# A change to a kernel

A Trainium2 kernel in raw Bass. Each change is traced through the code before it is run; then its result is given, and at the end why.

## The inputs

From the reference program:

~~~python
kernel_name = 'mk_flamingo_gated_d1_seqx_r4_d0d2cd'
~~~

The reference program's inputs, by name, type and shape:

~~~text
x: float32 [4, 512, 512]
ctx_512: float32 [4, 512, 128]
g_xattn: float32 [1]
g_ffn: float32 [1]
L0_xattn_W: float32 [1, 256]
L0_xattn_b: float32 [1]
L0_ffn_gate_w: float32 [16, 512]
L0_ffn_gate_up_packed: int32 [16, 64, 768]
L0_ffn_gate_up_scales: float32 [16, 4, 768]
L0_ffn_down_packed: int32 [16, 48, 512]
L0_ffn_down_scales: float32 [16, 3, 512]
L0_ffn_shared_gate_up_packed: int32 [64, 768]
L0_ffn_shared_gate_up_scales: float32 [4, 768]
L0_ffn_shared_down_packed: int32 [48, 512]
L0_ffn_shared_down_scales: float32 [3, 512]
~~~

## The kernel

This version passes the check below. Parts that the changes do not touch are left out, as marked.

~~~python
import math
from contextlib import ExitStack
import concourse.bass as bass
from concourse import mybir
F32, F16 = mybir.dt.float32, mybir.dt.float16
I32, U16 = mybir.dt.int32, mybir.dt.uint16
ALU = mybir.AluOpType
ACT = mybir.ActivationFunctionType
AX = mybir.AxisListType.X
P = 128
LN_EPS = 1e-5
P_ASEM = 0.6
# ... lines 13 to 16 left out
W_SCALE = 2.0 ** 8
R_SCALE = 2.0 ** 6
CODE_SCALE = 2.0 ** 14
SPLITTER = 2.0 ** 15 + 1
def gated_xattn_moe(nc, x, ctx_512, g_xattn, g_ffn, xattn_w, xattn_b, gate_w, gu_packed, gu_scales,
                    dn_packed, dn_scales, sh_gu_packed, sh_gu_scales, sh_dn_packed, sh_dn_scales, out):
    B, S, H = x.shape
    D = ctx_512.shape[2]
    E = gu_packed.shape[0]
    GU = gu_packed.shape[2]
    I = GU // 2
    NT = B * S // P
    TB = S // P
    HC = H // P
    IC = I // P
    GR = H // NIB
    G_GU = gu_scales.shape[1]
    RG = P // NIB
    NE = E + 1
    T = B * S
    ROW = H + E
# ... lines 38 to 40 left out
    assert B == 4
    assert T <= 2048
    assert D == P and H // G_GU == P and I // dn_scales.shape[1] == P and 2 * GR == P
    x_t = x.rearrange("b (i p) h -> b p i h", p=P)
    out_t = out[0:T].rearrange("(b i p) h -> b p i h", b=B, p=P)
    ctx_t = ctx_512.rearrange("b (i p) d -> b p i d", p=P)
    gu_s_dram = nc.dram_tensor("gu_scale_halves", (2, NE, G_GU, GU), F16, kind="Internal").ap()
    rows_dram = nc.dram_tensor("token_rows", (T + P, ROW), F32, kind="Internal").ap()
    dn_s_dram = nc.dram_tensor("dn_scale_halves", (2, NE, IC, H), F16, kind="Internal").ap()
    with ExitStack() as ctx:
# ... lines 51 to 54 left out
        def sem(name):
            return ctx.enter_context(nc.semaphore(name))
        X = sb("X", [P, NT, H], F32)
        xT = sb("xT", [P, NT, 2, HC, P], F16)
        wgu = sb("wgu", [P, 2, 2, HC, GU], F16)
        wdn = sb("wdn", [P, 2, 2, IC, H], F16)
        gu_raw = sb("gu_raw", [P, 2, GU], I32)
        dn_raw = sb("dn_raw", [P, 2, IC, H], I32)
        gu_sc = sb("gu_sc", [P, 2, 2, GU], F16)
        dn_sc = sb("dn_sc", [P, 2, 2, IC, H], F16)
        gu_half = sb("gu_half", [P, GU], U16)
        dq_sign = sb("dq_sign", [P, GU], U16)
        dq_mag = sb("dq_mag", [P, GU], U16)
        dq_code = sb("dq_code", [P, GU], F16)
# ... lines 69 to 78 left out
        ctxs = room_a[:, :].rearrange("p (i d) -> p i d", d=D)
        room_b = sb("room_b", [P, B * S], F32)
        ctxT = room_b[:, :].rearrange("p (b s) -> p b s", b=B)
# ... lines 82 to 116 left out
        r_sum = sb("r_sum", [P, NT], F32)
        tick = sb("tick", [P, 1], F32)
        pool_tick = sb("pool_tick", [P, 1], F32)
        cw = sb("cw", [P, NT, E], F32)
# ... lines 121 to 133 stand in the diff
        place = spare.rearrange("p b h -> p (b h)").bitcast(F16).rearrange("p (q i) -> p q i", i=NT)
        xg = room_b[:, 0:2 * ROW].rearrange("p (b n) -> p b n", b=2)
        at = [2 * ROW]
        def in_room_b(shape, dt):
            n = math.prod(shape[1:])
            piece = room_b[:, at[0]:at[0] + n]
            at[0] += n
            assert at[0] <= B * S
# ... lines 142 to 191 left out
        si_ps = (bank[7], bank[6])
        rt_ps = bank[7]
        xT_ps = bank[7].bitcast(F16)
        ld_const = sem("ld_const")
# ... lines 196 to 201 stand in the diff
        pool_const = sem("pool_const")
        ctxT_ps_ready = sem("ctxT_ps_ready")
        ctxT_ready = sem("ctxT_ready")
        wj_ready = sem("wj_ready")
# ... lines 206 to 218 left out
        xT_ready = sem("xT_ready")
# ... lines 220 to 238 left out
        vs = sem("vector_step")
# ... lines 240 to 262 left out
        block = ctx.enter_context(nc.Block())
        def chunk_h(ap, c):
            return ap.rearrange("p (q c) -> p c q", c=HC)[:, c, :]
        def load_expert(sp, gp, dp, buf, n):
# ... lines 267 to 333 stand in the diff
            sp.dma_start(out[T:T + P, :].rearrange("p (a n) -> p a n", a=4),
                         zeros[:, 0:H // 4].unsqueeze(1).broadcast_to([P, 4, H // 4])).then_inc(st_out, 16)
            sp.wait_ge(cw_ready, 1)
            sp.dma_start(rows_dram[0:T, H:ROW].rearrange("(i p) e -> p i e", p=P), cw[:, :, :])\
                .then_inc(st_cw, 16)
            sp.wait_ge(dq_ready, 1)
            load_expert(sp, gu_packed[1], dn_packed[1], 0, 2)
            for b in range(B):
                sp.wait_ge(acc_done, (b + 1) * TB)
                sp.dma_start(out_t[b], X[:, b * TB:(b + 1) * TB, :]).then_inc(st_out, 16)
            sp.wait_ge(dq_ready, 2)
            load_expert(sp, gu_packed[2], dn_packed[2], 1, 3)
            with sp.Fori(1, E // 2 - 1) as h:
                sp.wait_ge(dq_ready, 2 * h + 1)
                load_expert(sp, gu_packed[2 * h + 1], dn_packed[2 * h + 1], 0, 2 * h + 2)
                sp.wait_ge(dq_ready, 2 * h + 2)
                load_expert(sp, gu_packed[2 * h + 2], dn_packed[2 * h + 2], 1, 2 * h + 3)
            sp.wait_ge(dq_ready, E - 1)
            load_expert(sp, gu_packed[E - 1], dn_packed[E - 1], 0, E)
            sp.wait_ge(st_out, 16 * (B + 1))
        @block.gpsimd
        def _(pool):
# ... lines 356 to 363 left out
            for dst, pattern, base, mult in ((token1[:, :], [[P, NT]], 1, 1), (dump_row[:, :], [[0, 1]], DUMP + 1, 1),
                                             (iota_s[:, :], [[1, SLOTS]], 0, 0),
                                             (before_s[:, :], [[16, SLOTS // 2], [16, 2]], 0, 0)):
                nc.gpsimd.iota(dst, pattern, base=base, channel_multiplier=mult,
# ... lines 368 to 376 left out
            def inverse_std(k, b):
                pool.wait_ge(ve_ready[k], b + 1)
                cols = slice(b * TB, (b + 1) * TB)
                nc.gpsimd.tensor_tensor(rstd[:, k, cols], veps[:, k, cols], mhalf[:, cols], ALU.pow).then_inc(rstd_ready[k], 1)
            def scaled_x(b):
                pool.wait_ge(ln_ready, b + 1)
                for i in range(b * TB, (b + 1) * TB):
                    nc.gpsimd.tensor_scalar(X[:, i, :], X[:, i, :], lnA[:, i:i + 1], lnB[:, i:i + 1],
                                            ALU.mult, ALU.add).then_inc(xmix_ready, 1)
            def norm_factors(b):
                pool.wait_ge(rstd_ready[1], b + 1)
                at = slice(b * TB, (b + 1) * TB)
                nc.gpsimd.tensor_scalar(xs2[:, at], rstd[:, 1, at], X_SCALE, None, ALU.mult).then_inc(xs2_ready, 1)
                nc.gpsimd.tensor_scalar(xm2[:, at], rstd[:, 1, at], -X_SCALE, None, ALU.mult).then_inc(xs2_ready, 1)
                pool.wait_ge(xs2_ready, 3 * b + 2)
                nc.gpsimd.tensor_tensor(xm2[:, at], xm2[:, at], mv2[:, at, 0], ALU.mult).then_inc(xs2_ready, 1)
                pool.wait_ge(xs2_ready, 3 * b + 3)
            def low_x(i):
                pool.wait_ge(xn_ready, i + 1)
                pool.wait_ge(xh_ready, i + 1)
                nc.gpsimd.tensor_tensor(xhl[:, i % ROWS_AHEAD, 1, :], xn[:, i % 2, :], xhl[:, i % ROWS_AHEAD, 0, :],
                                        ALU.subtract).then_inc(xl_ready, 1)
            def low_halves_x(b):
                for i in range(b * TB, (b + 1) * TB):
# ... lines 401 to 427 left out
            def hold_wait():
                nc.gpsimd.tensor_tensor(pool_tick[:, :], ones[:, 0:1], ones[:, 0:1], ALU.mult)
            def gather(s, b):
                if not isinstance(s, int) or s >= 2:
# ... lines 432 to 439 left out
            def add(s, b):
                pool.wait_ge(st_out, 16 * (B + 1))
                if not isinstance(s, int) or s >= 2:
# ... lines 443 to 445 left out
                if isinstance(s, int):
# ... lines 447 to 466 left out
            for k in range(-4, 0):
                add(2 * inner + 4 + k, k % 2)
            for b in range(2):
# ... lines 470 to 475 stand in the diff
            a.dma_start(bias[:, :], xattn_b.unsqueeze(0).broadcast_to([P, 1])).then_inc(ld_const, 16)
# ... lines 477 to 482 stand in the diff
                a.wait_ge(ctxT_ps_ready, b + 1)
                nc.scalar.activation(ctxT[:, b, :], tp_ps[b % 2][:, :], ACT.Copy).then_inc(ctxT_ready, 1)
            def scores(b):
                a.wait_ge(sj_ready, b + 1)
                a.wait_ge(si_ready, b + 1)
                for i in range(b * TB, (b + 1) * TB):
                    nc.scalar.activation(sig[:, i, :], sj_ps[b][:, :], ACT.Sigmoid,
                                         bias=si[:, i:i + 1]).then_inc(sig_ready, 1)
            def high_x(i):
                a.wait_ge(xs2_ready, 3 * (i // TB) + 3)
                if i >= ROWS_AHEAD:
                    a.wait_ge(xT_ps_ready, i - ROWS_AHEAD + 1)
                    a.wait_ge(st_rows[i % ROWS_AHEAD], 16 * (i // ROWS_AHEAD))
                nc.scalar.activation(xhl[:, i % ROWS_AHEAD, 0, :], X[:, i, :], ACT.Identity, scale=xs2[:, i:i + 1],
                                     bias=xm2[:, i:i + 1]).then_inc(xh_ready, 1)
                if i >= 2:
                    a.wait_ge(xl_ready, i - 1)
                nc.scalar.activation(xn[:, i % 2, :], X[:, i, :], ACT.Identity, scale=xs2[:, i:i + 1],
                                     bias=xm2[:, i:i + 1]).then_inc(xn_ready, 1)
# ... lines 502 to 524 stand in the diff
            def gate(s, b):
                a.wait_ge(gu_done, s + 1)
                if not isinstance(s, int) or s >= 2:
                    a.wait_ge(act_done, s - 1)
                nc.scalar.activation(sg[:, b, :], g_ps[b][:, 0:I], ACT.Silu,
                                     scale=1.0 / (X_SCALE * W_SCALE)).then_inc(sg_done, 1)
            def high_halves(s, b):
                a.wait_ge(act_done, s + 1)
                if not isinstance(s, int) or s >= 2:
                    a.wait_ge(at_done, s - 1)
                nc.scalar.activation(acth[:, b, 0, :], act[:, b, :], ACT.Copy).then_inc(ah_done, 1)
            def copy_aT(s, b):
                a.wait_ge(at_done, s + 1)
                if not isinstance(s, int) or s >= 2:
                    a.wait_ge(y_done, s - 1)
                nc.scalar.activation(aT[:, b].rearrange("p a c t -> p (a c t)"), at_ps, ACT.Copy).then_inc(aT_done, 1)
            def take_rows(r, b):
                a.wait_ge(xg_ld[b], 8 * (r - b) + 16)
                if not isinstance(r, int) or r >= 2:
# ... lines 544 to 546 left out
                if not isinstance(r, int) or r >= 2:
                    a.wait_ge(gu_done, NT + r - 1)
                nc.scalar.activation(xTs[:, b, :], xT_ps, ACT.Copy).then_inc(xTs_done, 1)
            def take_y(r, b):
                a.wait_ge(y_done, NT + r + 1)
# ... lines 552 to 562 stand in the diff
                    a.wait_ge(lsub_ready, 1)
                    nc.scalar.activation(r_exp[:, :, :], lg[:, :, :], ACT.Exp, scale=1.0 / (X_SCALE * R_SCALE)).then_inc(exp_ready, 1)
                if i == NT - 1:
                    take_rows(0, 0)
                activate(i, i % 2)
                if 4 <= i < NT // 2:
                    high_x(2 * i)
                if i in WITH_X:
                    copy_xT(2 * i - 1)
                if i == 2:
                    for k in range(TB, 2 * TB):
                        high_x(k)
                if 4 <= i < NT // 2:
                    high_x(2 * i + 1)
# ... lines 577 to 582 left out
            def slot(r, b, rows=True):
# ... lines 584 to 586 left out
                activate(NT + r, b)
                if not isinstance(r, int) or r >= 1:
# ... lines 589 to 599 left out
        def _(v):
            count = [0]
            def step(ins, wait=True):
                count[0] += 1
                ins.then_inc(vs, 1)
                if wait:
# ... lines 606 to 618 stand in the diff
            step(nc.vector.tensor_scalar(dn_shift[:, :], dn_shift[:, :], NIB - 1, 2, ALU.bitwise_and,
                                         ALU.logical_shift_left), wait=False)
            def norm_stats(st, agg, k, b):
                tiles = range(b * TB, (b + 1) * TB)
                for i in tiles:
                    step(nc.vector.bn_stats(st[:, i, :], X[:, i, :]), wait=i == tiles[-1])
                for i in tiles:
                    step(nc.vector.bn_aggr(agg[:, i, :], st[:, i, :]), wait=i == tiles[-1])
                nc.vector.tensor_scalar(veps[:, k, b * TB:(b + 1) * TB], agg[:, b * TB:(b + 1) * TB, 1], LN_EPS, None,
                                        ALU.add).then_inc(ve_ready[k], 1)
            def split_gates():
                step(nc.vector.tensor_scalar(gws[:, :], gws[:, :], R_SCALE, None, ALU.mult))
                step(nc.vector.tensor_copy(gw_hl[:, 0, :], gws[:, :]))
                nc.vector.tensor_tensor(gw_hl[:, 1, :], gws[:, :], gw_hl[:, 0, :], ALU.subtract).then_inc(gw_ready, 1)
                v.wait_ge(tg_ready, 1)
                step(nc.vector.tensor_scalar(tg[:, 2:3], tg[:, 0:1], P_ASEM, None, ALU.mult), wait=False)
                step(nc.vector.tensor_scalar(tg[:, 3:4], tg[:, 0:1], 1.0 - P_ASEM, None, ALU.mult), wait=False)
                step(nc.vector.tensor_scalar(shared_w[:, :], tg[:, 1:2], 1.0 / (X_SCALE * W_SCALE), None, ALU.mult))
            def x_factors(b):
                v.wait_ge(rstd_ready[0], b + 1)
                at = slice(b * TB, (b + 1) * TB)
                step(nc.vector.tensor_scalar(lnA[:, at], rstd[:, 0, at], tg[:, 3:4], None, ALU.mult))
                step(nc.vector.tensor_tensor(lnB[:, at], lnA[:, at], mv[:, at, 0], ALU.mult))
                step(nc.vector.tensor_scalar(lnB[:, at], lnB[:, at], -1.0, None, ALU.mult), wait=False)
                nc.vector.tensor_scalar(lnA[:, at], lnA[:, at], 1.0, None, ALU.add).then_inc(ln_ready, 1)
            def attend(b):
                for i in range(b * TB, (b + 1) * TB):
                    v.wait_ge(xmix_ready, i + 1)
                    v.wait_ge(sig_ready, i + 1)
                    nc.vector.scalar_tensor_tensor(X[:, i, :], sig[:, i, :], tg[:, 2:3], X[:, i, :],
                                                   ALU.mult, ALU.add).then_inc(x1_ready, 1)
            def second_stats(b):
                v.wait_ge(x1_ready, (b + 1) * TB)
                norm_stats(stats2, mv2, 1, b)
            def route():
                v.wait_ge(lgh_ready, 1)
                step(nc.vector.tensor_tensor(lg[:, :, :], lg_ps[:, :].rearrange("p (t k e) -> p t k e", k=2, e=E)[:, :, 0, :],
                                             lgh[:, :, :], ALU.add))
                for i in range(NT):
                    step(nc.vector.max(top8[:, i, :], lg[:, i, :]), wait=(i == NT - 1))
                kth = top8[:, :, TOP_K - 1:TOP_K].broadcast_to([P, NT, E])
                step(nc.vector.tensor_tensor(r_gt[:, :, :], lg[:, :, :], kth, ALU.is_gt), wait=False)
                step(nc.vector.tensor_tensor(r_eq[:, :, :], lg[:, :, :], kth, ALU.is_equal))
                nc.vector.tensor_tensor(lg[:, :, :], lg[:, :, :], top8[:, :, 0:1].broadcast_to([P, NT, E]),
                                        ALU.subtract).then_inc(lsub_ready, 1)
                step(nc.vector.tensor_reduce(r_need[:, :], r_gt[:, :, :], AX, ALU.add), wait=False)
                step(nc.vector.tensor_tensor_scan(r_run[:, :, :].rearrange("p t e -> p (t e)"),
                                                  r_keep[:, :, :].rearrange("p t e -> p (t e)"),
                                                  r_eq[:, :, :].rearrange("p t e -> p (t e)"), 0.0, ALU.mult, ALU.add))
                step(nc.vector.tensor_tensor(r_run[:, :, :], r_run[:, :, :],
                                             r_need[:, :].unsqueeze(2).broadcast_to([P, NT, E]), ALU.add))
                step(nc.vector.scalar_tensor_tensor(r_eq[:, :, :], r_run[:, :, :], float(TOP_K), r_eq[:, :, :], ALU.is_le,
                                                    ALU.mult))
                nc.vector.tensor_tensor(sel, r_gt[:, :, :], r_eq[:, :, :], ALU.add).then_inc(sel_ready, 1)
            def token_weights():
                v.wait_ge(exp_ready, 1)
                v.wait_ge(sel_ready, 1)
                step(nc.vector.tensor_tensor(r_exp[:, :, :], r_exp[:, :, :], sel, ALU.mult))
                step(nc.vector.tensor_reduce(r_sum[:, :], r_exp[:, :, :], AX, ALU.add))
                step(nc.vector.reciprocal(r_sum[:, :], r_sum[:, :]))
                step(nc.vector.tensor_scalar(r_sum[:, :], r_sum[:, :], shared_w[:, 0:1], None, ALU.mult))
                nc.vector.tensor_tensor(cw[:, :, :], r_exp[:, :, :], r_sum[:, :].unsqueeze(2).broadcast_to([P, NT, E]),
                                        ALU.mult).then_inc(cw_ready, 1)
            def ranks():
                v.wait_ge(count_ready, 1)
                step(nc.vector.tensor_tensor_scan(r_run[:, :, :].rearrange("p e i -> p (e i)"),
                                                  r_keep[:, :, :].rearrange("p e i -> p (e i)"),
                                                  rt_ps[:, NT * E:2 * NT * E], 0.0, ALU.mult, ALU.add))
                step(nc.vector.tensor_tensor(rank, r_run[:, :, :],
                                             rt_ps[:, 0:NT * E].rearrange("p (e i) -> p e i", i=NT), ALU.add))
            def positions():
                step(nc.vector.tensor_scalar(start_f[:, :], first_f[:, :], float(P), 1.0, ALU.mult, ALU.add))
                step(nc.vector.tensor_tensor(rank, rank, start_f[:, :].unsqueeze(2).broadcast_to([P, E, NT]), ALU.add))
                step(nc.vector.tensor_tensor(g_pos, rank.rearrange("p e i -> p i e"), sel, ALU.mult))
# ... lines 693 to 699 left out
            def tables():
# ... lines 701 to 703 left out
                step(nc.vector.tensor_tensor_scan(cum_f[:, :], ones[:, 0:E], tiles_f[:, :], 0.0, ALU.mult, ALU.add))
                step(nc.vector.tensor_tensor(first_f[:, :], cum_f[:, :], tiles_f[:, :], ALU.subtract))
            def last_tables():
# ... lines 707 to 711 left out
                step(nc.vector.tensor_scalar(pairs_i[:, :], odd_f[:, :], 0.5, -2.0, ALU.mult, ALU.add), wait=False)
                step(nc.vector.scalar_tensor_tensor(first_tiles_i[:, :], first_f[:, :], float(TILES_ROOM), tiles_f[:, :],
                                                    ALU.mult, ALU.add))
            def slot_tables(part):
                by_expert = [P, SLOTS, E]
                if part == 0:
                    step(nc.vector.tensor_tensor(slot_ge, iota_s[:, :].unsqueeze(2).broadcast_to(by_expert),
                                                 cum_f[:, :].unsqueeze(1).broadcast_to(by_expert), ALU.is_ge))
                else:
# ... lines 721 to 723 left out
                    step(nc.vector.tensor_tensor(first_of_expert[:, 1:], slot_f[:, 1:], slot_f[:, :-1], ALU.subtract))
                    step(nc.vector.tensor_tensor(first_of_expert[:, :], first_of_expert[:, :], before_s[:, :], ALU.mult))
                    step(nc.vector.tensor_scalar(others_i[:, :], first_of_expert[:, :], 16.0, None, ALU.max))
                    nc.vector.memset(tick[:, 0:1], 0.0).then_inc(route_ready, 1)
            def lists():
# ... lines 729 to 731 left out
                step(nc.vector.scalar_tensor_tensor(tokf, tok0, dump_row[:, 0:1], ps, ALU.mult, ALU.add))
                step(nc.vector.tensor_scalar(tok, tokf, -1.0, None, ALU.add))
                nc.vector.memset(tick[:, 0:1], 0.0).then_inc(route_ready, 1)
            PARTS = HC
            COLS = IC * H // PARTS
            G_STEPS, D_STEPS = 6, 5
            N_STEPS = 1 + PARTS * (G_STEPS + D_STEPS)
            def end_of(n):
                return (n + 1) * N_STEPS + (0 if isinstance(n, int) and n == E else 1)
            def dequant(n, buf, g, d, fill=None, free=None):
                if isinstance(n, int) and n == 0:
                    done = 1 + g * G_STEPS if d is None else 1 + PARTS * G_STEPS + d * D_STEPS
                elif d is None:
                    done = n * N_STEPS + 1
                elif g is None:
                    done = end_of(n) - D_STEPS
                else:
                    done = n * N_STEPS + 1 + G_STEPS + d * (G_STEPS + D_STEPS)
                at = [0]
                def link(ins, wait=True):
                    at[0] += 1
                    ins.then_inc(dqs, 1)
                    if wait:
                        v.wait_ge(dqs, done + at[0])
                v.wait_ge(dqs, done)
# ... lines 757 to 769 left out
                if d is not None:
                    cols = slice(d * COLS, (d + 1) * COLS) if isinstance(d, int) else bass.ds(d * COLS, COLS)
                    raw = dn_raw[:, buf].rearrange("p t n -> p (t n)")[:, cols]
# ... lines 773 to 780 left out
                if g is not None:
                    link(nc.vector.tensor_scalar(dq_code[:, :], dq_mag[:, :].bitcast(F16), CODE_SCALE, None, ALU.mult),
                         wait=d is None)
                if d is not None:
                    link(nc.vector.tensor_scalar(dn_code[:, 0:COLS],
                                                 dn_bits[:, 0:COLS].bitcast(F16).rearrange("p (n f) -> p n f", f=2)[:, :, 1],
                                                 CODE_SCALE, None, ALU.mult))
                if g is not None:
                    for hl in range(2):
                        link(nc.vector.tensor_tensor(wgu[:, buf, hl, c, :], dq_code[:, :], gu_sc[:, buf, hl, :], ALU.mult),
                             wait=False)
                if d is not None:
                    if free is not None:
                        v.wait_ge(y_done, free)
                    for hl in range(2):
                        link(nc.vector.tensor_tensor(wdn[:, buf, hl].rearrange("p t n -> p (t n)")[:, cols],
                                                     dn_code[:, 0:COLS],
                                                     dn_sc[:, buf, hl].rearrange("p t n -> p (t n)")[:, cols], ALU.mult),
                             wait=False)
                assert at[0] == (g is not None) * G_STEPS + (d is not None) * D_STEPS
# ... lines 801 to 807 stand in the diff
                v.wait_ge(dqs, n * N_STEPS + 1 + G_STEPS + (PARTS - 1) * (G_STEPS + D_STEPS))
                nc.vector.memset(tick[:, 0:1], 0.0).then_inc(dqg_ready, 1)
                if not isinstance(n, int) or n < E:
                    take_words(n + 1, 1 - buf)
# ... lines 812 to 814 left out
            def first_stats(b):
                v.wait_ge(ld_x[b], 16)
                norm_stats(stats, mv, 0, b)
            def row_scores(b):
# ... lines 819 to 840 stand in the diff
                v.wait_ge(sg_done, s + 1)
                nc.vector.scalar_tensor_tensor(act[:, b, :], gu_ps[:, 2 + b, 0:I], weight, sg[:, b, :], ALU.mult,
                                               ALU.mult).then_inc(act_done, 1)
            def low_halves(s, b):
                v.wait_ge(ah_done, s + 1)
                nc.vector.tensor_tensor(acth[:, b, 1, :], act[:, b, :], acth[:, b, 0, :], ALU.subtract).then_inc(al_done, 1)
            def add_y(i):
                v.wait_ge(y_done, i + 1)
                nc.vector.scalar_tensor_tensor(X[:, i, :], y_ps[0][:, :], 1.0 / W_SCALE, X[:, i, :], ALU.mult,
                                               ALU.add).then_inc(acc_done, 1)
            def first_weights(k):
                if k == 0:
                    dequant(1, 1, 0, None)
                elif k < PARTS:
                    dequant(1, 1, k, k - 1)
                else:
                    end_gate_up(1, 1)
                    dequant(1, 1, None, PARTS - 1)
                    end_dequant(1)
                    dequant(2, 0, 0, None)
            def mark(j):
# ... lines 862 to 868 left out
                step(nc.vector.tensor_tensor(values[:, j % 2], pos_slot[:, j, :].unsqueeze(1).broadcast_to(by_slot),
                                             slot_place[:, :, :], ALU.is_equal), wait=False)
                nc.vector.tensor_tensor(onehot[:, j % 2], pos_row[:, j, :].unsqueeze(1).broadcast_to([P, P, NT]), place,
                                        ALU.is_equal).then_inc(onehot_ready, 1)
                v.wait_ge(vs, count[0])
                nc.vector.tensor_tensor(values[:, j % 2], token1[:, :].unsqueeze(1).broadcast_to(by_slot), values[:, j % 2],
# ... lines 875 to 880 stand in the diff
                    x_factors(2)
                    x_factors(3)
                    attend(2)
                    second_stats(2)
# ... lines 885 to 895 left out
                if i == 9:
                    route()
# ... lines 898 to 908 left out
                if i == NT - 2:
                    last_tables()
                    slot_tables(0)
# ... lines 912 to 920 stand in the diff
                    low_halves(d // 2, d // 2)
            v.wait_ge(dqs, 1 + PARTS * (G_STEPS + D_STEPS))
            nc.vector.memset(tick[:, 0:1], 0.0).then_inc(dq_ready, 1)
            take_words(1, 1)
            attend(1)
            add_y(0)
            second_stats(1)
            for i in range(2, NT):
                activations(i, i % 2, shared_w[:, 0:1])
                add_y(i - 1)
# ... lines 931 to 939 left out
            def expert(e, buf_next, add_last=False):
# ... lines 941 to 951 left out
                dequant(n, buf_next, 1, 0, fill=lambda: low_halves(first + NT, first % 2), free=first + NT)
                if add_last:
                    add_y(NT - 1)
                for k in range(1, PARTS - 1):
                    with v.If(tiles > k):
                        head(first + k, e)
                        dequant(n, buf_next, k + 1, k, fill=lambda: low_halves(first + k + NT, (first + k) % 2))
                    with v.Else():
                        dequant(n, buf_next, k + 1, k)
                end_gate_up(n, buf_next)
                with v.If(tiles > PARTS - 1):
                    routed_slot(first + PARTS - 1, e)
                dequant(n, buf_next, None, PARTS - 1)
                end_dequant(n)
                with v.If(tiles > PARTS):
                    with v.Fori(PARTS, tiles) as k:
                        routed_slot(first + k, e)
                if not isinstance(e, int) or e < E - 2:
                    dequant(n + 1, 1 - buf_next, 0, None)
# ... lines 971 to 979 left out
        def _(pe):
            pe.wait_ge(pool_const, POOL_CONST)
            def transpose_ctx(b):
                pe.wait_ge(ld_ctx[b], 16)
                if b >= 2:
                    pe.wait_ge(ctxT_ready, b - 1)
                for t in range(TB):
                    mm = nc.tensor.transpose(tp_ps[b % 2][:, t * P:(t + 1) * P], ctxs[:, b * TB + t, :], id32[:, :])
                mm.then_inc(ctxT_ps_ready, 1)
            def score_parts(b):
                pe.wait_ge(ctxT_ready, b + 1)
                if b >= 2:
                    pe.wait_ge(si_ready, b - 1)
                for t in range(TB):
                    i = b * TB + t
                    mm = nc.tensor.matmul(si_ps[b % 2][:, i:i + 1], ctxT[:, b, t * P:(t + 1) * P], wij[:, 0:1], start=True,
                                          stop=True)
# ... lines 997 to 1011 stand in the diff
                for c in range(HC):
                    mm = nc.tensor.transpose(dst[:, c * E:(c + 1) * E], chunk_h(gw_hl[:, hl, :], c), id16[0:E, 0:E])
                mm.then_inc(gwT_ps_ready, 1)
            pe.wait_ge(gwT_ready, 2)
            def transpose_x(i):
                pe.wait_ge(xl_ready, i + 1)
                if i >= 1:
                    pe.wait_ge(xT_ready, i)
                for k in range(2 * HC):
                    mm = nc.tensor.transpose(xT_ps[:, k * P:(k + 1) * P], chunk_h(xhl[:, i % ROWS_AHEAD, k // HC, :], k % HC), id16[:, :])
                mm.then_inc(xT_ps_ready, 1)
            def route(i):
                pe.wait_ge(xT_ready, i + 1)
                for k in range(2 * HC):
                    mm = nc.tensor.matmul(lg_ps[:, i * 2 * E:(i + 1) * 2 * E], xT[:, i, k // HC, k % HC, :], gwT[:, k % HC, :],
                                          start=(k == 0), stop=(k == 2 * HC - 1))
                mm.then_inc(lg_ps_ready, 1)
            def gate_up(s, b, x, w, half):
                if half == 0 and (not isinstance(s, int) or s >= 2):
                    pe.wait_ge(act_done, s - 1)
                for c in range(half * HC // 2, (half + 1) * HC // 2):
# ... lines 1033 to 1037 left out
                if half == 1:
                    mm.then_inc(gu_done, 1)
            def transpose_act(s, b):
                pe.wait_ge(ah_done, s + 1)
                pe.wait_ge(al_done, s + 1)
                if not isinstance(s, int) or s >= 1:
                    pe.wait_ge(aT_done, s)
                for hl in range(2):
                    for t in range(IC):
                        k = hl * IC + t
                        mm = nc.tensor.transpose(at_ps[:, k * P:(k + 1) * P], acth[:, b, hl, t * P:(t + 1) * P], id16[:, :])
                mm.then_inc(at_done, 1)
            def down(s, b, w):
                pe.wait_ge(aT_done, s + 1)
                shared = isinstance(s, int) and s < NT
                if isinstance(s, int) and 1 <= s <= NT:
                    pe.wait_ge(acc_done, s)
                elif not isinstance(s, int) or s >= NT + 2:
# ... lines 1056 to 1063 left out
            def transpose_rows(r, b):
                pe.wait_ge(xg_ld[b], 8 * (r - b) + 16)
                if not isinstance(r, int) or r >= 1:
# ... lines 1067 to 1071 left out
            def count():
# ... lines 1073 to 1076 left out
            def list_tokens(j):
                pe.wait_ge(onehot_ready, j + 1)
                pe.wait_ge(values_ready, j + 1)
                for i in range(NT):
                    mm = nc.tensor.matmul(rt_ps[:, 0:SLOTS], onehot[:, j % 2, :, i], values[:, j % 2, :, i],
                                          start=(j == 0 and i == 0), stop=(j == TOP_K - 1 and i == NT - 1))
                mm.then_inc(list_ready, 1)
# ... lines 1084 to 1099 stand in the diff
                shared_gate_up(i, 0)
                if i == 2:
# ... lines 1102 to 1110 stand in the diff
                if i == NT - 1:
# ... lines 1112 to 1117 stand in the diff
                    route(2 * i - 2)
                if i == 10:
                    count()
# ... lines 1121 to 1125 left out
            def slot(r, b, rows=True):
# ... lines 1127 to 1138 left out
                if isinstance(r, int) and r == 0:
# ... lines 1140 to 1173 left out
~~~

## The check

Each version is built for the chip and then run in the instruction-level simulator with its race detector on. The run must end, and the outputs must be finite and agree with the reference within bounds. A version can fail by a data race, a semaphore race, a deadlock, NaN or inf, wrong values, a read of memory that it has not written, or a refusal by the build. The simulator fills memory that was never written with NaN and refuses most reads of bytes that still belong to an earlier tile.

## Change 1, to the kernel above

~~~diff
--- before.py
+++ after.py
@@ -121,13 +121,13 @@
         shared_w = sb("shared_w", [P, 1], F32)
         zeros = sb("zeros", [P, ROW // 4], F32)
         SC_SH, SD_SH = G_GU * GU // P, IC * H // P
-        sc_cut = [0, SC_SH, SC_SH * NE, SC_SH * NE + SD_SH, (SC_SH + SD_SH) * NE]
+        sc_cut = [0, SC_SH, SC_SH + SD_SH, SC_SH * NE + SD_SH, (SC_SH + SD_SH) * NE]
         SCW = sc_cut[-1]
         sc_room = wgu[:, 1].rearrange("p a c n -> p (a c n)")
         sc_all = sc_room[:, 0:2 * SCW].bitcast(F32)
         sc_top = sc_room[:, 2 * SCW:4 * SCW].bitcast(F32)
         sc_rest = sc_room[:, 4 * SCW:6 * SCW].bitcast(F32)
-        sc_h = sc_room[:, 4 * SCW:6 * SCW].rearrange("p (a n) -> p a n", a=2)
+        sc_h = sc_room[:, 6 * SCW:8 * SCW].rearrange("p (a n) -> p a n", a=2)
         onehot = room_a[:, :].bitcast(F16).rearrange("p (b q i) -> p b q i", b=2, i=NT)
         values = mix_room[:, 1:3].rearrange("p k b h -> p (k b h)").bitcast(F16)[:, 0:2 * SLOTS * NT]\
             .rearrange("p (b s i) -> p b s i", b=2, i=NT)
@@ -196,6 +196,9 @@
         ld_x = [sem(f"ld_x{b}") for b in range(B)]
         ld_ctx = [sem(f"ld_ctx{b}") for b in range(B)]
         ld_sc = sem("ld_sc")
+        ld_sc_sh = sem("ld_sc_sh")
+        ld_first = sem("ld_first")
+        split_ready = sem("split_ready")
         st_sc_sh = sem("st_sc_sh")
         st_sc = sem("st_sc")
         ld_w = [sem("ld_w0"), sem("ld_w1")]
@@ -267,67 +270,79 @@
             load_words(sp, gp, dp, buf)
             load_scales(sp, buf, n)
         def load_words(sp, gp, dp, buf):
+            load_gate_words(sp, gp, buf, ld_w[buf])
+            load_down_words(sp, dp, buf)
+        def load_gate_words(sp, gp, buf, landed):
             for f in range(2):
                 sp.dma_start(gu_raw[f:P:2, buf, :].bitcast(U16)[:, 0:2 * GU - f], gp.bitcast(U16)[:, f:])\
-                    .then_inc(ld_w[buf], 16)
+                    .then_inc(landed, 16)
+        def load_down_words(sp, dp, buf):
             for t in range(IC):
                 sp.dma_start(dn_raw[:, buf, t, :],
                              dp[t * RG:(t + 1) * RG].unsqueeze(1).broadcast_to([RG, NIB, H])).then_inc(ld_w[buf], 16)
         def load_scales(sp, buf, n):
+            load_gate_scales(sp, buf, n, ld_w[buf])
+            load_down_scales(sp, buf, n)
+        def load_gate_scales(sp, buf, n, landed):
             for hl in range(2):
                 sp.dma_start(gu_sc[:, buf, hl, :],
-                             gu_s_dram[hl, n].unsqueeze(1).broadcast_to([G_GU, P // G_GU, GU])).then_inc(ld_w[buf], 16)
+                             gu_s_dram[hl, n].unsqueeze(1).broadcast_to([G_GU, P // G_GU, GU])).then_inc(landed, 16)
+        def load_down_scales(sp, buf, n):
             for hl in range(2):
                 sp.dma_start(dn_sc[:, buf, hl, :, :],
                              dn_s_dram[hl, n].unsqueeze(0).broadcast_to([P, IC, H])).then_inc(ld_w[buf], 16)
         LOADS = 2 + 2 + IC + 2
-        def loaded(n):
-            return 16 * LOADS * (n // 2 + 1)
+        FIRST_LOADS = 4
+        def loaded(n, buf):
+            return 16 * LOADS * (n // 2 + 1) - (16 * FIRST_LOADS if buf == 0 else 0)
         POOL_CONST = 15
         LEAD = 64
         lead = sb("lead", [P, LEAD], F16)
         WITH_X = range(3, NT // 2 + 1)
-        SPLIT_STEPS = 5
         @block.sync
         def _(sp):
             def columns(k):
                 return slice(sc_cut[k], sc_cut[k + 1])
             def spread(ap, k):
                 return ap.rearrange("(p n) -> p n", n=sc_cut[k + 1] - sc_cut[k])
-            for k, ap in enumerate((sh_gu_scales.rearrange("g n -> (g n)"), gu_scales.rearrange("e g n -> (e g n)"),
-                                    sh_dn_scales.rearrange("g n -> (g n)"), dn_scales.rearrange("e g n -> (e g n)"))):
-                sp.dma_start(sc_all[:, columns(k)], spread(ap, k)).then_inc(ld_sc, 16)
-            def load_ctx(b):
-                sp.dma_start(ctxs[:, b * TB:(b + 1) * TB, :], ctx_t[b]).then_inc(ld_ctx[b], 16)
+            def load_scale_columns(k, ap, landed):
+                sp.dma_start(sc_all[:, columns(k)], spread(ap, k)).then_inc(landed, 16)
             def load_x(b):
                 sp.dma_start(X[:, b * TB:(b + 1) * TB, :], x_t[b]).then_inc(ld_x[b], 16)
-            load_ctx(0)
-            load_x(0)
-            for b in range(1, B):
-                load_ctx(b)
-            load_x(1)
-            sp.wait_ge(vs, SPLIT_STEPS)
-            for part, done in ((0, st_sc_sh), (1, st_sc)):
-                for k, dram in ((part, gu_s_dram), (2 + part, dn_s_dram)):
+            def store_scale_halves(part, done):
+                for k, dram in ((2 * part, gu_s_dram), (2 * part + 1, dn_s_dram)):
                     for hl in range(2):
                         flat = dram[hl, part:1 + part * E].rearrange("e g n -> (e g n)")
                         sp.dma_start(spread(flat, k), sc_h[:, hl, columns(k)]).then_inc(done, 16)
-                if part == 0:
-                    load_words(sp, sh_gu_packed, sh_dn_packed, 0)
-            sp.wait_ge(st_sc_sh, 64)
-            load_scales(sp, 0, 0)
-            sp.wait_ge(ld_w[0], 16 * LOADS)
-            for b in range(2, B):
-                load_x(b)
-            load_words(sp, gu_packed[0], dn_packed[0], 1)
-            sp.wait_ge(st_sc, 64)
-            load_scales(sp, 1, 1)
-            for i in range(NT):
+            def store_rows(i):
                 sp.wait_ge(xh_ready, i + 1)
                 sp.wait_ge(xl_ready, i + 1)
                 sp.dma_start(rows_dram[i * P:(i + 1) * P, 0:H],
                              xhl[:, i % ROWS_AHEAD].rearrange("p a h -> p (a h)").bitcast(F32))\
                     .then_inc(st_rows[i % ROWS_AHEAD], 16)
+            load_scale_columns(0, sh_gu_scales.rearrange("g n -> (g n)"), ld_sc_sh)
+            load_scale_columns(1, sh_dn_scales.rearrange("g n -> (g n)"), ld_sc_sh)
+            load_gate_words(sp, sh_gu_packed, 0, ld_first)
+            sp.wait_ge(split_ready, 1)
+            store_scale_halves(0, st_sc_sh)
+            sp.wait_ge(st_sc_sh, 64)
+            load_gate_scales(sp, 0, 0, ld_first)
+            load_down_words(sp, sh_dn_packed, 0)
+            load_down_scales(sp, 0, 0)
+            load_x(1)
+            load_scale_columns(2, gu_scales.rearrange("e g n -> (e g n)"), ld_sc)
+            load_scale_columns(3, dn_scales.rearrange("e g n -> (e g n)"), ld_sc)
+            for b in range(2, B):
+                load_x(b)
+            load_words(sp, gu_packed[0], dn_packed[0], 1)
+            for i in range(TB):
+                store_rows(i)
+            sp.wait_ge(split_ready, 2)
+            store_scale_halves(1, st_sc)
+            sp.wait_ge(st_sc, 64)
+            load_scales(sp, 1, 1)
+            for i in range(TB, NT):
+                store_rows(i)
             sp.wait_ge(pool_const, POOL_CONST)
             sp.dma_start(rows_dram[T:T + P, :].rearrange("p (a n) -> p a n", a=4),
                          zeros[:, :].unsqueeze(1).broadcast_to([P, 4, ROW // 4])).then_inc(rows_zero, 16)
@@ -470,6 +485,10 @@
                 pool.wait_ge(added[b], 16 * inner + 32)
         @block.scalar
         def _(a):
+            def load_ctx(b):
+                a.dma_start(ctxs[:, b * TB:(b + 1) * TB, :], ctx_t[b]).then_inc(ld_ctx[b], 16)
+            load_ctx(0)
+            a.dma_start(X[:, 0:TB, :], x_t[0]).then_inc(ld_x[0], 16)
             for k in range(2):
                 a.dma_start(wij[:, k:k + 1], xattn_w.rearrange("o (k p) -> k p o", p=P)[k],
                              allow_slow_non_contiguous=True).then_inc(ld_const, 16)
@@ -477,6 +496,8 @@
             a.dma_start(gates[:, 0:1], g_xattn.unsqueeze(0).broadcast_to([P, 1])).then_inc(ld_const, 16)
             a.dma_start(gates[:, 1:2], g_ffn.unsqueeze(0).broadcast_to([P, 1])).then_inc(ld_const, 16)
             a.dma_start(gws[:, :], gate_w).then_inc(ld_const, 16)
+            for b in range(1, B):
+                load_ctx(b)
             a.wait_ge(ld_const, 16 * 6)
             nc.scalar.activation(tg[:, 0:2], gates[:, :], ACT.Tanh).then_inc(tg_ready, 1)
             def copy_ctxT(b):
@@ -502,23 +523,25 @@
             def copy_xT(i):
                 a.wait_ge(xT_ps_ready, i + 1)
                 nc.scalar.activation(xT[:, i].rearrange("p a c t -> p (a c t)"), xT_ps, ACT.Copy).then_inc(xT_ready, 1)
-            for b in range(B - 1):
-                copy_ctxT(b)
+            copy_ctxT(0)
+            copy_ctxT(1)
             scores(0)
-            copy_ctxT(B - 1)
+            copy_ctxT(2)
             scores(1)
+            copy_ctxT(3)
+            scores(2)
+            scores(3)
             for hl in range(2):
                 a.wait_ge(gwT_ps_ready, hl + 1)
                 nc.scalar.activation(gwT[:, :, hl * E:(hl + 1) * E],
                                      tp_ps[hl][:, 0:HC * E // 2].bitcast(F16).rearrange("p (c e) -> p c e", e=E),
                                      ACT.Copy).then_inc(gwT_ready, 1)
-            scores(2)
-            scores(3)
-            for i in range(TB):
-                high_x(i)
-                if i:
-                    copy_xT(i - 1)
-            copy_xT(TB - 1)
+            high_x(0)
+            high_x(1)
+            copy_xT(0)
+            high_x(2)
+            copy_xT(1)
+            high_x(3)
             def activate(s, b):
                 gate(s, b)
                 high_halves(s, b)
@@ -552,11 +575,14 @@
                 if not isinstance(r, int) or r >= 2:
                     a.wait_ge(added[b], 8 * (r - b))
                 nc.scalar.activation(y_sb[:, b, :], y_ps[b][:, :], ACT.Copy, scale=1.0 / W_SCALE).then_inc(yev_done, 1)
-            for i in range(2):
-                activate(i, i)
+            activate(0, 0)
+            copy_xT(2)
+            activate(1, 1)
             copy_aT(0, 0)
             for i in range(2, NT):
                 copy_aT(i - 1, (i - 1) % 2)
+                if i == 2:
+                    copy_xT(3)
                 if i in WITH_X:
                     copy_xT(2 * i - 2)
                 if i == 11:
@@ -606,13 +632,15 @@
                     v.wait_ge(vs, count[0])
             for k in range(LEAD):
                 nc.vector.memset(lead[:, k:k + 1], 0.0)
-            v.wait_ge(ld_sc, 64)
-            step(nc.vector.tensor_scalar(sc_top, sc_all, SPLITTER, None, ALU.mult))
-            step(nc.vector.tensor_tensor(sc_rest, sc_top, sc_all, ALU.subtract))
-            step(nc.vector.tensor_tensor(sc_top, sc_top, sc_rest, ALU.subtract))
-            step(nc.vector.tensor_scalar(sc_h[:, 0, :], sc_top, W_SCALE, None, ALU.mult))
-            step(nc.vector.scalar_tensor_tensor(sc_h[:, 1, :], sc_all, W_SCALE, sc_h[:, 0, :], ALU.mult, ALU.subtract))
-            assert count[0] == SPLIT_STEPS
+            def split_scales(at):
+                step(nc.vector.tensor_scalar(sc_top[:, at], sc_all[:, at], SPLITTER, None, ALU.mult))
+                step(nc.vector.tensor_tensor(sc_rest[:, at], sc_top[:, at], sc_all[:, at], ALU.subtract))
+                step(nc.vector.tensor_tensor(sc_top[:, at], sc_top[:, at], sc_rest[:, at], ALU.subtract))
+                step(nc.vector.tensor_scalar(sc_h[:, 0, at], sc_top[:, at], W_SCALE, None, ALU.mult))
+                nc.vector.scalar_tensor_tensor(sc_h[:, 1, at], sc_all[:, at], W_SCALE, sc_h[:, 0, at], ALU.mult,
+                                               ALU.subtract).then_inc(split_ready, 1)
+            v.wait_ge(ld_sc_sh, 32)
+            split_scales(slice(0, sc_cut[2]))
             v.wait_ge(ld_const, 16 * 6)
             v.wait_ge(pool_const, POOL_CONST)
             nc.vector.tensor_scalar(wj_all[:, :], ones[:, :], wij[:, 1:2], None, ALU.mult).then_inc(wj_ready, 1)
@@ -801,7 +829,10 @@
             def take_words(n, buf):
                 if not isinstance(n, int) or n:
                     v.wait_ge(dqs, n * N_STEPS + 1 - D_STEPS - 1)
-                v.wait_ge(ld_w[buf], loaded(n))
+                if isinstance(n, int) and n == 0:
+                    v.wait_ge(ld_first, 16 * FIRST_LOADS)
+                else:
+                    v.wait_ge(ld_w[buf], loaded(n, buf))
                 words = gu_raw[:, buf, :].bitcast(U16).rearrange("p (n f) -> p n f", f=2)
                 nc.vector.tensor_copy(gu_half[:, :], words[:, :, 0]).then_inc(dqs, 1)
             def end_gate_up(n, buf):
@@ -819,22 +850,22 @@
                 v.wait_ge(si_ps_ready, b + 1)
                 at = slice(b * TB, (b + 1) * TB)
                 nc.vector.tensor_scalar(si[:, at], si_ps[b % 2][:, at], bias[:, 0:1], None, ALU.add).then_inc(si_ready, 1)
+            split_gates()
             first_stats(0)
             row_scores(0)
-            split_gates()
             x_factors(0)
-            first_stats(1)
+            take_words(0, 0)
+            dequant(0, 0, 0, None)
             row_scores(1)
             attend(0)
-            x_factors(1)
             row_scores(2)
             second_stats(0)
             row_scores(3)
-            take_words(0, 0)
-            for k in range(PARTS):
+            for k in range(1, PARTS):
                 dequant(0, 0, k, None)
             v.wait_ge(dqs, 1 + PARTS * G_STEPS)
             nc.vector.memset(tick[:, 0:1], 0.0).then_inc(dqg_ready, 1)
+            first_stats(1)
             def activations(s, b, weight):
                 if not isinstance(s, int) or s >= 2:
                     v.wait_ge(at_done, s - 1)
@@ -875,6 +906,8 @@
                                         ALU.mult).then_inc(values_ready, 1)
             def after_shared_slot(i):
                 if i == 2:
+                    v.wait_ge(ld_sc, 32)
+                    split_scales(slice(sc_cut[2], SCW))
                     first_stats(2)
                     first_stats(3)
                 if i == 3:
@@ -912,9 +945,12 @@
                     slot_tables(1)
                 if i == NT - 1:
                     first_weights(PARTS)
+            v.wait_ge(ld_w[0], loaded(0, 0))
             for d in range(PARTS):
                 if d % 2 == 0:
                     dequant(0, 0, None, d)
+                    if d == 0:
+                        x_factors(1)
                 else:
                     dequant(0, 0, None, d)
                     activations(d // 2, d // 2, shared_w[:, 0:1])
@@ -997,15 +1033,12 @@
                 mm.then_inc(si_ps_ready, 1)
                 nc.tensor.matmul(sj_ps[b][:, :], wj_all[:, :], ctxT[:, b, :], start=True, stop=True).then_inc(sj_ready, 1)
             transpose_ctx(0)
-            transpose_ctx(1)
             pe.wait_ge(wj_ready, 1)
             pe.wait_ge(ld_const, 16 * 6)
             score_parts(0)
-            transpose_ctx(2)
-            score_parts(1)
-            transpose_ctx(3)
-            score_parts(2)
-            score_parts(3)
+            for b in range(1, B):
+                transpose_ctx(b)
+                score_parts(b)
             pe.wait_ge(gw_ready, 1)
             for hl in range(2):
                 dst = tp_ps[hl][:, 0:HC * E // 2].bitcast(F16)
@@ -1084,16 +1117,17 @@
             def shared_gate_up(i, half):
                 gate_up(i, i % 2, lambda k: xT[:, i, k // HC, k % HC, :], 0, half)
             pe.wait_ge(si_ready, B)
-            for i in range(TB):
-                transpose_x(i)
-                if i:
-                    route(i - 1)
+            transpose_x(0)
             pe.wait_ge(sig_ready, NT)
             pe.wait_ge(dqg_ready, 1)
-            for i in range(2):
-                for half in range(2):
-                    shared_gate_up(i, half)
-            route(TB - 1)
+            shared_gate_up(0, 0)
+            transpose_x(1)
+            route(0)
+            shared_gate_up(0, 1)
+            shared_gate_up(1, 0)
+            transpose_x(2)
+            route(1)
+            shared_gate_up(1, 1)
             transpose_act(0, 0)
             for i in range(2, NT):
                 b = i % 2
@@ -1102,9 +1136,12 @@
                     pe.wait_ge(dq_ready, 1)
                     down(0, 0, 0)
                 transpose_act(i - 1, 1 - b)
+                if i == 2:
+                    transpose_x(3)
+                    route(2)
+                if i in WITH_X and i > 3:
+                    transpose_x(2 * i - 2)
                 if i in WITH_X:
-                    transpose_x(2 * i - 2)
-                if i in WITH_X and i > 3:
                     route(2 * i - 3)
                 if i == 9:
                     route(NT - 1)
@@ -1112,6 +1149,8 @@
                     pe.wait_ge(route_ready, 1)
                     transpose_rows(0, 0)
                 shared_gate_up(i, 1)
+                if i == 3:
+                    transpose_x(2 * i - 2)
                 down(i - 1, 1 - b, 0)
                 if i in WITH_X:
                     transpose_x(2 * i - 1)
~~~

### Trace

1. Hunks in order.
   - Buffers: `sc_cut` is reordered, and `sc_h` moves to columns `6*SCW:8*SCW` of `sc_room`, which is `wgu[:, 1]`.
   - Semaphores: `ld_sc_sh`, `ld_first` and `split_ready` are new.
   - Loaders: gate and down loads are separated, `loaded(n, buf)` subtracts `16 * FIRST_LOADS` for buffer 0, and `SPLIT_STEPS` goes.
   - Sync queue: shared scales and words come first. Expert scales, `X` batches 2 and 3, expert words, rows 0 to 3, then the expert scale halves follow.
   - Scalar: it issues the ctx loads and `X` batch 0; scores and `copy_xT` are rearranged.
   - Vector: `split_scales` is run in two parts, the second in `after_shared_slot(2)`. `take_words(0, 0)` comes earlier, `first_stats(1)` and `x_factors(1)` later.
   - Tensor: ctx transposes and score parts are interleaved with each other, `transpose_x` and `route` with the gate matmuls.

2. Do the new cuts match their tensors? Widths are `SC_SH`, `SD_SH`, `SC_SH*(NE-1)` = `SC_SH*E`, and `SD_SH*NE - SD_SH` = `SD_SH*E`. `load_scale_columns` uses 0 and 1 for the shared tensors, 2 and 3 for the experts. `store_scale_halves(part)` uses `2 * part` for gate and `2 * part + 1` for down. The pieces agree.

3. Does `sc_h` fit in the room? With `H // G_GU == P` and `IC = I / P`, `SC_SH` is `HC*GU/P` and `SD_SH` is `HC*IC = HC*GU/(2P)`, so `8*SCW` is `12*HC*GU*NE/P` against a room of `2*HC*GU`. It fits while `NE` is at most 21. `lg_ps` takes `NT*2*E` columns; with 16 tiles and one 512-column bank, `E` is at most 16 and `NE` at most 17. Nothing points to an overrun. The move also separates `sc_h` from `sc_rest`, whose bytes it formerly reused.

4. Is the first split ordered? Two DMAs add 32 to `ld_sc_sh`, and the vector waits for 32. That is the full count for both, as the Trainium skill's DMA page requires for landed data. Inside, each `step` waits on `vs`; the last instruction increments `split_ready`. Sync waits for `split_ready` 1, stores four pieces, and waits for `st_sc_sh` 64 before loading the gate scales. Closed by `sp.wait_ge(st_sc_sh, 64)`.

5. First weights. `ld_first` receives two gate word loads and two gate scale loads, 64 in all, and `take_words(0, 0)` waits for `16 * FIRST_LOADS` = 64. `ld_w[0]` receives `IC` down words and two down scales, `16*(IC+2)`; `loaded(0, 0)` is `16*(6+IC) - 64`, the same. The wait stands before the `d` loop, so `dn_raw` and `dn_sc` are landed when read. For `n = 2` the total grows by `16 * LOADS` and the subtraction still matches.

6. Second weights, first visit. `ld_w[1]` is fed by `load_words(sp, gu_packed[0], dn_packed[0], 1)`, which gives `16*(2+IC)`, and by `load_scales(sp, 1, 1)`, which gives another 64. `loaded(1, 1)` is `16 * LOADS` = `16*(6+IC)`. So a wait for `loaded(1, 1)` needs the scale loads too; the words alone leave it 64 short.

7. What must happen before `load_scales(sp, 1, 1)`? On the sync queue stand `sp.wait_ge(split_ready, 2)`, `store_scale_halves(1, st_sc)` and `sp.wait_ge(st_sc, 64)`. The second `split_ready` increment can come only from the second `split_scales` call, `split_scales(slice(sc_cut[2], SCW))`, inside `if i == 2:` of `after_shared_slot`.

8. Where does the vector stand when that call is due? After the `d` loop the printed order is `v.wait_ge(dqs, 1 + PARTS * (G_STEPS + D_STEPS))`, the memset for `dq_ready`, `take_words(1, 1)`, `attend(1)`, `add_y(0)`, `second_stats(1)`, then `for i in range(2, NT):`. In `take_words(1, 1)`, `n` is 1, so the special case for 0 is skipped and `v.wait_ge(ld_w[buf], loaded(n, buf))` waits for `16 * LOADS` on `ld_w[1]`.

9. Could `after_shared_slot(2)` run ahead of it? The printed `d` loop calls `dequant`, `x_factors(1)`, `activations` and `low_halves` only. The prologue from `split_gates()` to `first_stats(1)` is printed and has no such call. The call itself is in left-out lines of the `i` loop, whose index begins at 2, after `take_words(1, 1)`. No other increment of `split_ready` is added. The vector therefore waits for `ld_w[1]` at `16*(6+IC)`, sync waits for `split_ready` at 2 before the last four loads, and the increment lies behind the waiting vector instruction. The cycle is closed: vector, sync, vector. In the version before the change the whole split ran at the start, so `take_words(1, 1)` had no such dependence.

10. Would something stop the run earlier?
    - Sync reaches its wait: `store_rows(0)` to `store_rows(3)` need `xh_ready` and `xl_ready` up to 4, from scalar and pool work on batch 0. Scalar does `high_x(0)`, `high_x(1)`, `copy_xT(0)`, `high_x(2)`, `copy_xT(1)`, `high_x(3)`.
    - `copy_xT(1)` needs `transpose_x(1)`, which the tensor engine issues after `dqg_ready` and `shared_gate_up(0, 0)`. The vector sets `dqg_ready` before `first_stats(1)`, so nothing circles there.
    - `x_factors(1)` needs `rstd_ready[0]` at 2 from the pool, whose order is in left-out lines. Should that stall, the failure is of the same kind.

11. PSUM neighbours. `xT_ps` is `bank[7]`, shared with `si_ps[0]`; the tensor engine waits `si_ready` at `B` before `transpose_x(0)`, so the vector's reads are done. Each later `transpose_x(i)` waits `xT_ready` at `i`, so the scalar copy is finished. `score_parts(b)` for `b >= 2` waits `si_ready` at `b - 1`; `transpose_ctx(b)` waits `ctxT_ready` at `b - 1`. These accesses are ordered by semaphores, and no conflict turns up ahead of the stall.

12. `split_gates()` moved ahead of `first_stats(0)`: `gws` is covered by the earlier `v.wait_ge(ld_const, 16 * 6)`, and `tg` by `tg_ready`. `X` batch 0 from scalar is covered by `ld_x[0]`. The later overwrite of `wgu[:, 1]` by `dequant(1, 1, ...)` would be behind `st_sc`, through the very wait that cannot be met.

13. Weighing: the printed lines show one fault, certain on every schedule. `take_words(1, 1)` asks for loads that depend on a split placed later on the same engine's program. Races and bad values were not found before it. The forecast is that the run stops with vector and sync waiting on each other.

Verdict before the run: it deadlocks (chance of passing: 3 in 100).

### Result

The version produced NaN or inf.

~~~text
NonfiniteError: xT has 253 nan elements, 1.544189453125%
~~~

## Trying a fix

The message counts 253 NaNs at 1.544189453125%, so the read held 16384 elements: one 128 by 128 block, the size of a matmul operand from `xT`. The change puts `shared_gate_up(0, 0)` before `route(0)` and `shared_gate_up(1, 0)` before `route(1)`, yet only `route` and the next `transpose_x` wait for the row's `xT_ready`. `gate_up` can read before `copy_xT`. The share fits float32 bytes read as float16, likely `sig` in the same room. Rows 2 and 3 have the same gap. A wait for `i + 1` inside `shared_gate_up` covers all four. Steps 6 to 9 found a separate deadlock at `take_words(1, 1)`; the second split must precede it.

~~~diff
--- before.py
+++ after.py
@@ -907,6 +907,4 @@
             def after_shared_slot(i):
                 if i == 2:
-                    v.wait_ge(ld_sc, 32)
-                    split_scales(slice(sc_cut[2], SCW))
                     first_stats(2)
                     first_stats(3)
@@ -958,4 +956,6 @@
             v.wait_ge(dqs, 1 + PARTS * (G_STEPS + D_STEPS))
             nc.vector.memset(tick[:, 0:1], 0.0).then_inc(dq_ready, 1)
+            v.wait_ge(ld_sc, 32)
+            split_scales(slice(sc_cut[2], SCW))
             take_words(1, 1)
             attend(1)
@@ -1116,4 +1116,5 @@
                 mm.then_inc(list_ready, 1)
             def shared_gate_up(i, half):
+                pe.wait_ge(xT_ready, i + 1)
                 gate_up(i, i % 2, lambda k: xT[:, i, k // HC, k % HC, :], 0, half)
             pe.wait_ge(si_ready, B)
~~~

Each shared gate matmul now follows its `copy_xT`; every such copy has its transpose issued earlier, so no new wait stands ahead of the transpose that it needs. The second split now precedes `take_words(1, 1)`, and its four `st_sc` stores and the scale loads can complete, provided `store_rows(3)` needs nothing later from the vector engine. The left-out pool order and `gate_up` lines are the main risk, with a later fault hidden by the NaN stop. Chance of passing: 77 in 100.

The patched version passed the check.

The run confirms that the patched version has no fault the check sees; it was not run on a chip. The `xT_ready` wait cures the early read. The moved split was not tested alone, and the alias with `sig` stays a guess. Given up is the split's later place in `after_shared_slot(2)`: `attend(1)`, `add_y(0)` and `second_stats(1)` now also follow it. Moving `take_words(1, 1)` after the split in `after_shared_slot(2)` would also break this cycle, provided that the call of `first_weights(0)`, which is in left-out lines, comes later still.

## Why change 1 failed

The rule comes from the Trainium skill's overview page: engines are independent processors, and only a semaphore orders a read after another engine's write.

Before the change, `transpose_x(TB - 1)` and `route(TB - 2)` waited for `xT_ready` at 3 ahead of slots 0 and 1, and `route(TB - 1)` waited for 4 ahead of slots 2 and 3.

The message does not name the row; in this program it is row 0, since `shared_gate_up(0, 0)` is the first read of `xT` and no wait orders it after `copy_xT(0)`. Row 3 lies behind `down(1, 1, 0)`, which needs `add_y(0)` and so comes after the stall.

The second rule is that an increment a wait needs may not lie behind that wait. Before the change the whole split ran at the start of the vector program, so the expert scale loads needed nothing later from it.

A chip would be harmed by the first fault too: it could multiply stale bytes (not run).

The trace in hindsight. Step 10 left a gap, though its statements about order hold. It placed `copy_xT(1)` after "`dqg_ready` and `shared_gate_up(0, 0)`" and checked only for a circle, not whether that call's operand was ready. Step 11 cited the wait on `xT_ready` only for reuse of `xT_ps`, and no step listed the readers of `xT`. Step 13's "Races and bad values were not found before it" therefore rested on an unvisited access. Its "one fault" is false, since there were two, and its ranking was wrong: the early read does not wait for anything behind the stall. For row 0 the last waits are `sig_ready` and `dqg_ready`. Rows 1 and 2 add `xl_ready` for their own row and `xT_ready` for the row before, and row 2 also `ah_done`, `al_done` and `act_done` at 1. None of these depends on `take_words(1, 1)`.

The cycle of steps 6 to 9 holds on recount: 16*(2+IC) against 16*(6+IC). No run shown reported it, because the NaN stopped the run first. The patched version lacks it, as the second split now precedes `take_words(1, 1)`. The sums of steps 3 and 5 hold.

To carry over. When transposes or matmuls on TensorE are reordered, list for each moved matmul the semaphore that covers its SBUF operand's copy, since a wait that protected it may belong to a neighbour now issued later. A deadlock found further on does not rank first until the reads before it are checked.
